# A change to a kernel

A Trainium2 kernel in raw Bass. Each change is traced through the code before it is run; then its result is given, and at the end why.

## The inputs

From the reference program:

~~~python
kernel_name = 'mk_perceiver_d1_seqx_r4_5c6122'
~~~

The reference program's inputs, by name, type and shape:

~~~text
x: float32 [8, 64, 256]
ctx_1024: float32 [8, 1601, 256]
L0_xattn_Wq: float32 [256, 256]
L0_xattn_bq: float32 [256]
L0_xattn_Wk: float32 [256, 256]
L0_xattn_bk: float32 [256]
L0_xattn_Wv: float32 [256, 256]
L0_xattn_bv: float32 [256]
L0_xattn_Wo: float32 [256, 256]
L0_xattn_bo: float32 [256]
L0_attn_key: float32 [4, 512, 256]
L0_attn_value: float32 [4, 512, 256]
L0_attn_in_proj_weight: float32 [768, 256]
L0_attn_out_proj_weight: float32 [256, 256]
L0_ffn_Wg: float32 [256, 8]
L0_ffn_bg: float32 [8]
L0_ffn_W1: float32 [8, 256, 1024]
L0_ffn_b1: float32 [8, 1024]
L0_ffn_W2: float32 [8, 1024, 256]
L0_ffn_b2: float32 [8, 256]
~~~

## The kernel

This version passes the check below. Parts that the changes do not touch are left out, as marked.

~~~python
from contextlib import ExitStack
import concourse.bass as bass
from concourse import mybir
F32 = mybir.dt.float32
F32R = mybir.dt.float32r
BF16 = mybir.dt.bfloat16
ACT = mybir.ActivationFunctionType
ALU = mybir.AluOpType
AX = mybir.AxisListType
P = 128
B, Q, D = 8, 64, 256
S = 1601
H, DK = 16, 16
DC = D // P
HG = P // DK
G = H // HG
PAIRS = HG // 2
TOK = B * Q
TT = TOK // P
KT = -(-S // P)
ROWS = [min(P, S - P * k) for k in range(KT)]
CW = 402
CH = [0, 400, 800, S - CW]
NC = len(CH)
EDGE = [0] + [c + CW for c in CH]
ROW_TILES = 2
RT = P // ROW_TILES
RH = HG // ROW_TILES
E, HID = 8, 1024
HC = HID // P
EPS = 1e-5
SCALE = 0.25
FAR = -1e30
STEPS = 2 * KT
CONST_DMAS, LATE_DMAS = 2, 6
CONSTS_MADE = 4
RING = 5
TILE_LINKS = 23
K_UNITS = G * NC
PIECES = 4
PIECE = DC * HID // PIECES
K_AT = {k: [k] for k in range(K_UNITS)}
V_AT = {2: [0, 1]} | {k: [k - 1] for k in range(3, KT)}
def in_order(counts):
    return {k: range(sum(n for j, n in counts.items() if j < k), sum(n for j, n in counts.items() if j <= k))
            for k in counts}
M_PAIRS = K_UNITS * PAIRS // ROW_TILES
M_AT = in_order({1: 2, 2: 1, 3: 2, 4: 1, 5: 2, 6: 2, 7: 1, 8: 2, 9: 2, 10: 1})
SPLIT_AT = {2: (1, 3), 6: (2, 0), 8: (2, 1), 10: (2, 2)}
FIRST_K = {0: [0, 1], 1: [2, 3], 2: [4, 5], 3: [6, 7]}
FIRST_V = {1: [0], 2: [1], 3: [2, 3], 4: [4, 5], 5: [6, 7], 6: [8, 9], 7: [10], 8: [11]}
FIRST_M = in_order({1: 2, 2: 2, 3: 3, 4: 3, 5: 2, 6: 2, 7: 2})
FIRST_SPLIT = {0: [(0, 0), (0, 1)], 1: [(0, 2)], 2: [(0, 3)], 5: [(1, 0)], 7: [(1, 1)], 8: [(1, 2)]}
FIRST_STEPS = 10
SHIFT_AT = KT - 1
LAST_V_AT = 1
CHAIN_AT = {3: ["y1"], 5: ["xt1"], 6: ["qk", "v"], 8: ["s0"], 10: ["st00", "st01"], 12: ["s1"], 13: ["st10", "st11"],
            15: ["o0"], 16: ["o1"], 19: ["y2"], 21: ["xt2"], 22: ["router"], 24: ["gt"], 25: ["b2"]}
CHAIN_AT_LAST = {2: ["y1"], 4: ["xt1"], 5: ["qk", "v"], 7: ["s0"], 8: ["st00", "st01"], 10: ["s1"],
                 11: ["st10", "st11"], 12: ["o0", "o1"], 14: ["y2"], 16: ["xt2"], 17: ["router"], 19: ["gt"],
                 20: ["b2"]}
CHAIN_ALONE = {0: ["y1"], 2: ["xt1"], 3: ["qk", "v"], 5: ["s0", "s1"], 6: ["st00", "st01"], 7: ["st10", "st11"],
               8: ["o0"], 9: ["o1"], 11: ["y2"], 13: ["xt2"], 14: ["router"], 16: ["gt"], 17: ["b2"]}
SPLIT_W_AT = [5, 6, 7, 8, 9, 10, 11, 12]
FIRST_EXPERT_AT = [1, 2, 4, 7, 8, 10, 11, 12]
HALF = TT // 2
AFTER_WEIGHING = {"V", "VL"}
def both_tiles(pairs):
    return [("M", ROW_TILES * u + r) for u in pairs for r in range(ROW_TILES)]
READ_BY_ACT = {"v", "V", "VL", "X", "xt1", "qk", "st00", "st01", "st10", "st11", "xt2", "router", "gt"}
class Units:
    def __init__(self, before, batch_after, chain, own=True, after_shift=len(V_AT[SHIFT_AT])):
        chain = chain or {}
        self.chain = chain
        self.after_shift = after_shift
        self.before = before
        self.at = {}
        self.ahead = {}
        order = []
        for s in range(STEPS):
            bi, k = divmod(s, KT)
            self.ahead[s], row = step_units(k, own, batch_after > bi, chain.get(s, []))
            self.at[s] = []
            for kind, u in row:
                self.at[s].append((len(order), kind, u))
                order.append(kind)
        self.by_act = [k in READ_BY_ACT for k in order]
    def counts(self, n):
        a = sum(self.by_act[:n])
        return n, a, n - a
    def total(self):
        return self.counts(len(self.by_act))
    def wait_filled(self, eng, sem, n):
        eng.wait_ge(sem, self.before[0] + n + 1)
    def wait_read_act(self, eng, by_act, kind):
        n = next(n for s in range(STEPS) for n, k, _ in self.at[s] if k == kind)
        eng.wait_ge(by_act, self.before[1] + self.counts(n + 1)[1])
    def wait_shift(self, eng, by_act, bi):
        if bi == 0:
            eng.wait_ge(by_act, self.before[1] - self.after_shift)
        else:
            n = max(n for s in range(KT) for n, kind, _ in self.at[s] if kind == "X")
            eng.wait_ge(by_act, self.before[1] + self.counts(n + 1)[1])
    def wait_keys(self, eng, by_dve, bi):
        if bi == 0:
            eng.wait_ge(by_dve, self.before[2])
        else:
            n = max(n for s in range(KT) for n, kind, _ in self.at[s] if kind == "K")
            eng.wait_ge(by_dve, self.before[2] + self.counts(n + 1)[2])
    def wait_free(self, eng, by_act, by_dve, n):
        if n < RING:
            if n == 0 and not (isinstance(self.before[1], int) and self.before[1] == 0):
                eng.wait_ge(by_act, self.before[1])
                eng.wait_ge(by_dve, self.before[2])
            return
        a, d = self.counts(n - RING + 1)[1:]
        if self.by_act[n - RING]:
            eng.wait_ge(by_act, self.before[1] + a)
        else:
            eng.wait_ge(by_dve, self.before[2] + d)
def alternate(a, b):
    row = []
    while a or b:
        row += a[:1] + b[:1]
        a, b = a[1:], b[1:]
    return row
def step_units(k, own, following, chain):
    m = both_tiles(M_AT.get(k, [])) if following else []
    if following and k == SHIFT_AT:
        m = [("X", g) for g in range(G)]
    others = [("K", u) for u in K_AT.get(k, [])] if following else []
    others += [(c, 0) for c in chain]
    row = m + others
    ahead = len(m[:ROW_TILES])
    row += [("VL", KT - 1)] if own and k == LAST_V_AT else []
    row += [("V", u) for u in V_AT.get(k, [])] if following else []
    return ahead, row
def unit_of_max(u):
    c, rest = divmod(u, G * PAIRS)
    g, rest = divmod(rest, PAIRS)
    i, r = divmod(rest, ROW_TILES)
    width = EDGE[c + 1] - EDGE[c]
    return c, g, r * (PAIRS // ROW_TILES) + i, width + width % 2
def add(a, b, times=1):
    return tuple(x + times * y for x, y in zip(a, b))
def runs():
    prologue = Units((0, 0, 0), 0, None, False)
    order = []
    for s in range(FIRST_STEPS):
        others = [("K", u) for u in FIRST_K.get(s, [])] + [("V", u) for u in FIRST_V.get(s, [])]
        row = alternate([[o] for o in others], [both_tiles([u]) for u in FIRST_M.get(s, [])])
        row = [u for part in row for u in part]
        if s == FIRST_STEPS - 1:
            row = [("X", g) for g in range(G)]
        prologue.at[s] = [(len(order) + i, *r) for i, r in enumerate(row)]
        order += [kind for kind, _ in row]
    prologue.by_act = [k in READ_BY_ACT for k in order]
    first = Units(prologue.total(), 2, None, after_shift=0)
    start = add(first.before, first.total())
    middle_total = Units(start, 2, CHAIN_AT).total()
    def middle(t):
        return Units(add(start, middle_total, t - 1), 2, CHAIN_AT)
    last = Units(add(start, middle_total, TT - 2), 1, CHAIN_AT_LAST)
    tail = Units(add(last.before, last.total()), 0, CHAIN_ALONE, False)
    return prologue, first, middle, last, tail
PROLOGUE, FIRST, MIDDLE, LAST, TAIL = runs()
def perceiver_kernel(nc, x, ctx_t, w_t, wg_t, biases, bo_row, bg_row, w1, b1, w2, b2, eye, masks, causal, out):
    stack = ExitStack()
    with stack:
        def sem(name):
            return stack.enter_context(nc.semaphore(name))
        def sb(name, shape, dt=F32, where=stack):
            return where.enter_context(nc.sbuf_tensor(name, shape, dt))
# ... lines 174 to 179 left out
        unused = sb("unused", [P, 1])
        mask_sb = sb("mask_sb", [P, HG + 2])
        row_mask = sb("row_mask", [P, RH])
        bias_sb = sb("bias_sb", [P, 3, DC])
        bo_sb = sb("bo_sb", [1, D])
# ... lines 185 to 206 left out
        v2 = sb("v2", [P, D])
        qbd2 = sb("qbd2", [P, G, HG, Q])
        masked = sb("masked", [P, G * PAIRS, Q])
        own = masked[:, 0:2 * G, :]
# ... lines 211 to 225 left out
        with attn:
# ... lines 227 to 235 left out
            k_hi, k_lo = [], []
            for i in range(2):
                k_hi.append(sb(f"k_hi{i}", [P, G, S], F32R, attn))
                k_lo.append(sb(f"k_lo{i}", [P, G, S], F32R, attn))
            v_sb = sb("v_sb", [P, KT * D], F32, attn)
            probs = sb("probs", [P, 2, G * 512], F32, attn)
            prob_sum = sb("prob_sum", [P, G * 512], F32, attn)
            qbd_hi = sb("qbd_hi", [P, 2, G, RH, Q], F32R, attn)
            qbd_lo = sb("qbd_lo", [P, 2, G, RH, Q], F32R, attn)
            maxes = sb("maxes", [P, G * PAIRS, NC], F32, attn)
            neg_max = sb("neg_max", [P, G * PAIRS], F32, attn)
            shift = sb("shift", [P, G * PAIRS, P], BF16, attn)
            shift_rows = sb("shift_rows", [P, 2, G, 512], BF16, attn)
            w_raw = sb("w_raw", [P, 2, DC, D], F32, attn)
            xn_all = sb("xn_all", [P, TT, D], F32, attn)
            xn_all_t = sb("xn_all_t", [P, DC, TOK], F32, attn)
        moe = ExitStack()
        with moe:
            raw_0 = sb("raw_0", [P, 2, DC * HID], F32, moe)
            w_hi_0 = sb("w_hi_0", [P, 2, DC * HID], F32R, moe)
            w_lo_0 = sb("w_lo_0", [P, 2, DC * HID], F32R, moe)
            h_raw = sb("h_raw", [P, 2, TOK], F32, moe)
            h_hi = sb("h_hi", [P, 4, TOK], F32R, moe)
            h_lo = sb("h_lo", [P, 4, TOK], F32R, moe)
            qbd2_alone = sb("qbd2_alone", [P, G, HG, Q], F32, moe)
            shift2_alone = sb("shift2_alone", [P, G * PAIRS, P], BF16, moe)
            raw_sb = [raw_0, sb("raw_1", [P, 2, DC * HID], F32, moe)]
            w_hi = [w_hi_0, sb("w_hi_1", [P, 2, DC * HID], F32R, moe)]
            w_lo = [w_lo_0, sb("w_lo_1", [P, 2, DC * HID], F32R, moe)]
        bank = stack.enter_context(nc.psum_tensor("bank", [P, 8, 512], F32))
        UNIT, O = ROW_TILES, 7
        consts_in = sem("consts_in")
        late_in = sem("late_in")
        kv_weights_in = sem("kv_weights_in")
        weights_in = sem("weights_in")
        x_in = sem("x_in")
        ctx_in = [sem(f"ctx_in{i}") for i in range(2)]
        consts_made = sem("consts_made")
        exponent_made = sem("exponent_made")
        kv_weights_split = sem("kv_weights_split")
        stats_ready = sem("stats_ready")
        rstd_ready = sem("rstd_ready")
        xn_ready = sem("xn_ready")
        xt_psum = sem("xt_psum")
        xt_ready = sem("xt_ready")
        q_psum = sem("q_psum")
        q_hi_done = sem("q_hi_done")
        q_split = sem("q_split")
        bo_psum = sem("bo_psum")
        qbd_ready = sem("qbd_ready")
        ctx_hi_done = sem("ctx_hi_done")
        ctx_lo_done = sem("ctx_lo_done")
        filled = sem("filled")
        read_act = sem("read_act")
        read_dve = sem("read_dve")
        k_hi_done = sem("k_hi_done")
        shift_ready = sem("shift_ready")
        scores_done = sem("scores_done")
        exp_done = sem("exp_done")
        pv_done = sem("pv_done")
        summed = sem("summed")
# ... lines 297 to 319 left out
        def chunk_of_all(e, c):
            return (e + 1) * HC + c
        def is_first(b):
            return isinstance(b, int) and b == 0
        def sum_probabilities(engine, eng, b, k, s):
            n = b * KT + k
            eng.wait_ge(exp_done, n + 1)
            if k == 0:
                if not is_first(b):
                    eng.wait_ge(denom_done, b)
                acc = zero[:, 0:1].broadcast_to([P, G * 512])
            else:
                eng.wait_ge(summed, n)
                acc = prob_sum[0:ROWS[k], :]
            engine.tensor_tensor(prob_sum[0:ROWS[k], :], probs[0:ROWS[k], s % 2, :], acc[0:ROWS[k]],
                                 ALU.add).then_inc(summed, 1)
        @block.sync
        def _(sp):
            sp.dma_start(x_all[:, :, :], x).then_inc(x_in, 16)
            def load(b, c):
                if not (is_first(b) and c < 2):
                    sp.wait_ge(ctx_lo_done, b * NC + c - 1)
                sp.dma_start(ctx_raw[:, c % 2, :, 0:EDGE[c + 1] - EDGE[c]],
                             ctx_t[b, :, :, EDGE[c]:EDGE[c + 1]]).then_inc(ctx_in[c % 2], 16)
            def load_expert(e, i):
                sp.dma_start(raw_sb[i][:, 0], w1[e]).then_inc(w_in[i], 16)
                sp.dma_start(raw_sb[i][:, 1], w2[e]).then_inc(w_in[i], 16)
# ... lines 347 to 374 left out
        def _(pool):
# ... lines 376 to 378 left out
            nc.gpsimd.memset(ones_f[:, :], 1.0).then_inc(consts_made, 1)
            pool.dma_start(mask_sb[:, :], masks).then_inc(weights_in, 16)
            pool.dma_start(w_sb[:, 0], w_t[:, 0]).then_inc(weights_in, 16)
            pool.dma_start(w_sb[:, 1:6], w_t[:, 1:6]).then_inc(weights_in, 16)
            pool.wait_ge(exponent_made, 1)
            def inverse_root(n, width=1):
                pool.wait_ge(stats_ready, n)
                nc.gpsimd.tensor_tensor(rstd[:, 0:width], var_eps[:, 0:width], neg_half[:, 0:width],
                                        ALU.pow).then_inc(rstd_ready, 1)
# ... lines 388 to 390 left out
            def tile(t, more, chain):
                for s in range(STEPS):
                    bi, k = divmod(s, KT)
                    b = 2 * t + bi
                    if not more == bi == 1:
                        sum_probabilities(nc.gpsimd, pool, b, k, s)
                    if "y1" in chain.get(s, []):
                        inverse_root(2 * t)
                    if "y2" in chain.get(s, []):
                        inverse_root(2 * t + 1)
# ... lines 401 to 407 left out
        def _(act):
            def split_hi(b, c):
                act.wait_ge(ctx_in[c % 2], 16 * (2 * b + c // 2 + 1))
                nc.scalar.activation(ctx_hi[:, :, EDGE[c]:EDGE[c + 1]], ctx_raw[:, c % 2, :, 0:EDGE[c + 1] - EDGE[c]],
                                     ACT.Copy).then_inc(ctx_hi_done, 1)
            def unit(units, n, kind, u, t, b, parity):
                if kind == "M" or kind in ("y1", "s0", "s1", "o0", "o1", "y2", "b2"):
                    return
                src = bank[:, UNIT + n % RING, :]
                units.wait_filled(act, filled, n)
                if kind == "K":
# ... lines 419 to 421 left out
                elif kind in ("V", "VL"):
                    nc.scalar.activation(v_sb[0:ROWS[u], u * D:u * D + D], src[0:ROWS[u], 0:D],
                                         ACT.Copy).then_inc(read_act, 1)
                elif kind == "X":
# ... lines 426 to 437 left out
                elif kind.startswith("st"):
                    bi, g = int(kind[2]), int(kind[3])
                    rows = slice(bi * Q, bi * Q + Q)
                    nc.scalar.activation(probs2[rows, g * 512:g * 512 + 512], src[rows, :], ACT.Exp)\
                        .then_inc(read_act, 1)
                elif kind == "xt2":
# ... lines 444 to 448 left out
                elif kind == "router":
                    act.wait_ge(negmax_ready, t + 1)
                    nc.scalar.activation(logits[:, :], src[:, 0:E], ACT.Exp, bias=row_max[:, :],
                                         accum_out=row_sum[:, :]).then_inc(read_act, 1)
                elif kind == "gt":
                    nc.scalar.activation(gates_t[:, :], src[0:E, 0:P], ACT.Copy).then_inc(read_act, 1)
            def step(units, s, t, b, parity):
                for late in (False, True):
                    for n, kind, u in units.at[s]:
                        if (kind in AFTER_WEIGHING) == late and not (kind == "X" and units is not PROLOGUE):
                            unit(units, n, kind, u, t, b, parity)
            def prepare(k):
                for b, c in FIRST_SPLIT.get(k, []) if k else []:
                    split_hi(b, c)
                step(PROLOGUE, k, 0, 0, 0)
# ... lines 464 to 467 left out
            act.wait_ge(xt_psum, 1)
            nc.scalar.activation(xn_all_t[:, :, :], bank[:, 0:DC, :], ACT.Copy).then_inc(xt_ready, 1)
            prepare(0)
            act.wait_ge(q_psum, 1)
            for g in range(G):
                nc.scalar.activation(q_hi[:, :, g, :], bank[:, g, :].rearrange("p (b q) -> p b q", b=B),
                                     ACT.Identity, bias=bias_sb[:, 0, g:g + 1]).then_inc(q_hi_done, 1)
            for k in range(1, FIRST_STEPS):
                prepare(k)
            def split_w(i, count, j):
                w, part = divmod(j, PIECES)
                if j == 0:
                    act.wait_ge(w_in[i], count)
                at = slice(part * PIECE, part * PIECE + PIECE)
                nc.scalar.activation(w_hi[i][:, w, at], raw_sb[i][:, w, at], ACT.Copy).then_inc(w_hi_done, 1)
            def gelu(e, c, n, at, width, wait):
                act.wait_ge(h_psum, n + 1)
                if wait:
                    act.wait_ge(h_split, n - 1)
                nc.scalar.activation(h_raw[:, c % 2, 0:width], bank[:, at, 0:width],
                                     ACT.Gelu, bias=b1_sb[:, bass.ds(e, 1), c:c + 1].rearrange("p a b -> p (a b)"))\
                    .then_inc(h_ready, 1)
            def tile(t, units, more):
                for s in range(STEPS):
                    bi, k = divmod(s, KT)
                    b = 2 * t + bi
                    n = b * KT + k
                    if k == SHIFT_AT:
                        for m, kind, u in units.at[s][:units.ahead[s]]:
                            unit(units, m, kind, u, t - 1, b + 1, (bi + 1) % 2)
                    act.wait_ge(scores_done, n + 1)
                    if not (is_first(b) and k < 2):
                        act.wait_ge(pv_done, n - 1)
                        act.wait_ge(summed, n - 1)
                    nc.scalar.activation(probs[0:ROWS[k], s % 2, :].rearrange("p (g n) -> p g n", g=G),
                                         bank[0:ROWS[k], 0:ROW_TILES, :], ACT.Exp,
                                         scale=SCALE).then_inc(exp_done, 1)
                    step(units, s, t - 1, b + 1, (bi + 1) % 2)
                    if more == bi == 1 and k in SPLIT_W_AT:
                        split_w(0, 32, SPLIT_W_AT.index(k))
                    if k in SPLIT_AT and (more == 2 or more > bi and SPLIT_AT[k][0] == 1):
                        split_hi(b + SPLIT_AT[k][0], SPLIT_AT[k][1])
            tile(0, FIRST, 2)
            with act.Fori(1, TT - 1) as t:
                tile(t, MIDDLE(t), 2)
            tile(TT - 1, LAST, 1)
            act.wait_ge(late_in, LATE_DMAS * 16)
            for s in range(STEPS):
                for m, kind, u in TAIL.at[s]:
                    unit(TAIL, m, kind, u, TT - 1, B, 0)
                if s in FIRST_EXPERT_AT:
                    c = FIRST_EXPERT_AT.index(s)
                    gelu(0, c, c, c % 2, HALF * P, c >= 2)
            def experts(p, more):
                for i in range(2):
                    e = 2 * p + i
                    for c in range(HC):
                        gelu(e, c, chunk_of_all(e, c), c % 4, HALF * P if is_first(p) and i == 0 else TOK, True)
                        if i == 0 or more:
                            if c == PIECES and not (is_first(p) and i == 0):
                                act.wait_ge(y_chunk, chunk_of_all(e, 0))
                            split_w((i + 1) % 2, 32 * (p + 1 + i), c)
            experts(0, True)
            with act.Fori(1, E // 2 - 1) as p:
                experts(p, True)
            experts(E // 2 - 1, False)
        @block.vector
        def _(dve):
            links = [0, 0]
            def link(ins):
                links[0] += 1
                ins.then_inc(dve_step, 1)
                dve.wait_ge(dve_step, links[1] + links[0])
            def statistics(src, at=0):
                link(nc.vector.bn_stats(stats[:, at, :], src))
                nc.vector.memset(unused[:, :], 0.0)
                link(nc.vector.bn_aggr(mean_var[:, at, :], stats[:, at, :]))
            def normalize(dst, src, n, done, at=0):
                dve.wait_ge(rstd_ready, n)
                nc.vector.tensor_scalar(dst, src, mean_var[:, at, 0:1], rstd[:, at:at + 1], ALU.subtract,
                                        ALU.mult).then_inc(done, 1)
            def split_lo(b, c):
                dve.wait_ge(ctx_hi_done, b * NC + c + 1)
                nc.vector.tensor_tensor(ctx_lo[:, :, EDGE[c]:EDGE[c + 1]], ctx_raw[:, c % 2, :, 0:EDGE[c + 1] - EDGE[c]],
                                        ctx_hi[:, :, EDGE[c]:EDGE[c + 1]].bitcast(F32),
                                        ALU.subtract).then_inc(ctx_lo_done, 1)
            def own_heads(src, read, count):
                both = src.rearrange("p (w s q) -> p w s q", w=2 * G, s=2)
                link(nc.vector.tensor_scalar(odd, both[:, :, 1, :], mask_sb[:, HG + 1:HG + 2], None, ALU.mult))
                nc.vector.scalar_tensor_tensor(out=own, in0=both[:, :, 0, :], scalar=mask_sb[:, HG:HG + 1],
                                               in1=odd, op0=ALU.mult, op1=ALU.add).then_inc(read, 1)
                dve.wait_ge(read, count)
            def divide_heads(dst, done):
                link(nc.vector.reciprocal(own[:, G:2 * G, :], own[:, G:2 * G, :]))
                nc.vector.tensor_tensor(dst, own[:, 0:G, :], own[:, G:2 * G, :], ALU.mult).then_inc(done, 1)
            def on_diagonal(dst, values, done):
                nc.vector.tensor_tensor(dst, ident[:, :].unsqueeze(1).broadcast_to([P, G * PAIRS, P]),
                                        values.unsqueeze(2).broadcast_to([P, G * PAIRS, P]), ALU.mult).then_inc(done, 1)
            def spread_own_queries(bi, dst):
                nc.vector.tensor_tensor(
                    dst[:, :, :, :], q2_t[:, :, bi * Q:bi * Q + Q].unsqueeze(2).broadcast_to([P, G, HG, Q]),
                    mask_sb[:, 0:HG].unsqueeze(1).unsqueeze(3).broadcast_to([P, G, HG, Q]),
                    ALU.mult).then_inc(qbd2_ready, 1)
            def spread_queries(b, parity):
                mask = row_mask[:, :].unsqueeze(1).unsqueeze(3).broadcast_to([P, G, RH, Q])
                for part, dst in ((q_hi, qbd_hi), (q_lo, qbd_lo)):
                    values = part[:, bass.ds(b, 1)].rearrange("p b g q -> p (b g) q").bitcast(F32)
                    ins = nc.vector.tensor_tensor(dst[:, parity], values.unsqueeze(2).broadcast_to([P, G, RH, Q]),
                                                  mask, ALU.mult)
                ins.then_inc(qbd_ready, 1)
            def unit(units, n, kind, u, t, b, parity):
                src = bank[:, UNIT + n % RING, :]
                if kind == "K":
                    c, g = divmod(u, G)
                    dve.wait_ge(k_hi_done, b * K_UNITS + u + 1)
                    nc.vector.scalar_tensor_tensor(
                        out=k_lo[parity][:, g, EDGE[c]:EDGE[c + 1]], in0=src[:, EDGE[c] - CH[c]:CW],
                        scalar=bias_sb[:, 1, g:g + 1], in1=k_hi[parity][:, g, EDGE[c]:EDGE[c + 1]].bitcast(F32),
                        op0=ALU.add, op1=ALU.subtract).then_inc(read_dve, 1)
                elif kind == "router":
                    units.wait_filled(dve, filled, n)
# ... lines 589 to 601 left out
                elif kind in ("y1", "y2"):
                    x_tile = x_all[:, bass.ds(t, 1), :].rearrange("p a n -> p (a n)")
                    nc.vector.tensor_tensor(x1[:, :], src[:, 0:D], x_tile if kind == "y1" else x1[:, :],
                                            ALU.add).then_inc(read_dve, 1)
                elif kind in ("s0", "s1"):
                    nc.vector.tensor_tensor(masked[:, :, :], src.rearrange("p (n k) -> p n k", k=Q),
                                            causal_sb[:, :].unsqueeze(1).broadcast_to([P, G * PAIRS, Q]),
                                            ALU.add).then_inc(read_dve, 1)
                elif kind in ("o0", "o1"):
                    bi = int(kind[1])
                    own_heads(src, read_dve, units.before[2] + units.counts(n + 1)[2])
                    divide_heads(o2_t[:, :, bi * Q:bi * Q + Q], o2_ready)
                elif kind == "b2":
                    x_tile = x_all[:, bass.ds(t, 1), :].rearrange("p a n -> p (a n)")
                    nc.vector.tensor_tensor(x_tile, x1[:, :], src[:, 0:D], ALU.add).then_inc(read_dve, 1)
                    nc.vector.memset(unused[:, :], 0.0).then_inc(tile_done, 1)
            def after_units(units, s, *kinds):
                for n, kind, _ in units.at[s]:
# ... lines 620 to 623 left out
                    if kind in ("y1", "y2"):
                        statistics(x1[:, :])
                        nc.vector.tensor_scalar(var_eps[:, 0:1], mean_var[:, 0, 1:2], EPS, None,
                                                ALU.add).then_inc(stats_ready, 1)
                    elif kind in ("s0", "s1"):
                        link(nc.vector.tensor_reduce(neg_max2[:, :], masked[:, :, :], AX.X, ALU.max, negate=True))
                        on_diagonal((shift2_alone if units is TAIL and kind == "s1" else shift2)[:, :, :],
                                    neg_max2[:, :], shift2_ready)
            def route(units, t):
                units.wait_read_act(dve, read_act, "router")
                link(nc.vector.reciprocal(row_sum[:, :], row_sum[:, :]))
                link(nc.vector.tensor_scalar(logits[:, :], logits[:, :], row_sum[:, :], None, ALU.mult))
                mine = logits[:, :].unsqueeze(2).broadcast_to([P, E, E])
                other = logits[:, :].unsqueeze(1).broadcast_to([P, E, E])
                link(nc.vector.tensor_tensor(above[:, :, :], other, mine, ALU.is_gt))
                link(nc.vector.tensor_tensor(ties[:, :, :], other, mine, ALU.is_equal))
                link(nc.vector.tensor_tensor(ties[:, :, :], ties[:, :, :], earlier[:, :, :], ALU.mult))
                link(nc.vector.tensor_tensor(above[:, :, :], above[:, :, :], ties[:, :, :], ALU.add))
                link(nc.vector.tensor_reduce(rank[:, :], above[:, :, :], AX.X, ALU.add))
                nc.vector.scalar_tensor_tensor(out=gate_tile[:, :], in0=rank[:, :], scalar=1.5, in1=logits[:, :],
                                               op0=ALU.is_lt, op1=ALU.mult).then_inc(gates_ready, 1)
# ... lines 645 to 663 left out
            for t in range(TT):
                statistics(x_all[:, t, :], t)
            nc.vector.tensor_scalar(var_eps[:, :], mean_var[:, :, 1], EPS, None, ALU.add).then_inc(stats_ready, 1)
            dve.wait_ge(kv_weights_in, 16)
            for w, hi, lo in ((0, wk_hi, wk_lo), (1, wv_hi, wv_lo)):
                link(nc.vector.tensor_copy(hi[:, :, :], w_raw[:, w]))
                nc.vector.tensor_tensor(lo[:, :, :], w_raw[:, w], hi[:, :, :].bitcast(F32),
                                        ALU.subtract).then_inc(kv_weights_split, 1)
            for t in range(TT):
                normalize(xn_all[:, t, :], x_all[:, t, :], 1, xn_ready, t)
            dve.wait_ge(consts_in, CONST_DMAS * 16)
            nc.vector.tensor_copy(ident_bf[:, :], ident[:, :]).then_inc(consts_made, 1)
            def find_shift():
                link(nc.vector.tensor_reduce(neg_max[:, :], maxes[:, :, :], AX.X, ALU.max, negate=True))
                on_diagonal(shift[:, :, :], neg_max[:, :], shift_ready)
            def prepare(k):
                for b, c in FIRST_SPLIT.get(k, []):
                    split_lo(b, c)
                if k == FIRST_STEPS - 1:
                    dve.wait_ge(read_dve, PROLOGUE.total()[2])
                    find_shift()
                for n, kind, u in PROLOGUE.at[k]:
                    unit(PROLOGUE, n, kind, u, 0, 0, 0)
            prepare(0)
            for g in range(G):
                dve.wait_ge(q_hi_done, g + 1)
                nc.vector.scalar_tensor_tensor(
                    out=q_lo[:, :, g, :], in0=bank[:, g, :].rearrange("p (b q) -> p b q", b=B),
                    scalar=bias_sb[:, 0, g:g + 1], in1=q_hi[:, :, g, :].bitcast(F32), op0=ALU.add,
                    op1=ALU.subtract).then_inc(q_split, 1)
            dve.wait_ge(weights_in, 48)
            link(nc.vector.tensor_tensor(row_mask[:, :], mask_sb[:, 0:RH], mask_sb[:, RH:HG], ALU.add))
            dve.wait_ge(q_split, G)
            spread_queries(0, 0)
            for k in range(1, FIRST_STEPS):
                prepare(k)
            dve.wait_ge(late_in, LATE_DMAS * 16)
            nc.vector.tensor_copy(causal_bf[:, :], causal_sb[:, :])
            link(nc.vector.memset(earlier[:, :, :], 0.0))
            for e in range(1, E):
                nc.vector.memset(earlier[:, e, 0:e], 1.0)
            dve.wait_ge(bo_psum, 1)
            link(nc.vector.tensor_tensor(bo_all[:, :], bank[0:1, O, 0:D], bo_sb[:, :], ALU.add))
            def split_w(i, n, j):
                w, part = divmod(j, PIECES)
                at = slice(part * PIECE, part * PIECE + PIECE)
                dve.wait_ge(w_hi_done, n + 1)
                nc.vector.tensor_tensor(w_lo[i][:, w, at], raw_sb[i][:, w, at], w_hi[i][:, w, at].bitcast(F32),
                                        ALU.subtract).then_inc(w_split, 1)
            def tile(t, units, more, chain):
                for s in range(STEPS):
                    bi, k = divmod(s, KT)
                    b = 2 * t + bi
                    if more == bi == 1:
                        sum_probabilities(nc.vector, dve, b, k, s)
                    if k == 0 and more > bi:
                        if not is_first(b):
                            dve.wait_ge(scores_done, b * KT)
                        spread_queries(b + 1, (bi + 1) % 2)
                    if k == 1 and not is_first(b):
                        dve.wait_ge(denom_done, b)
                        at = (bi + 1) % 2 * Q
                        own_heads(bank[:, O, :], o_read, b)
                    if k == SHIFT_AT - 1 and more > bi:
                        n = max(n for j in range(s) for n, kind, _ in units.at[j] if kind == "M")
# ... lines 729 to 750 left out
            dve.wait_ge(denom_done, B)
            own_heads(bank[:, O, :], o_read, B)
            divide_heads(o_t[:, :, Q:2 * Q], o_ready)
            def gated_sum(e, first, last, at):
                for t in range(first, last):
                    ins = nc.vector.scalar_tensor_tensor(
                        out=x_all[:, t, :], in0=bank[:, at + t // 2, (t % 2) * D:(t % 2) * D + D],
                        scalar=gates[:, t, bass.ds(e, 1)], in1=x_all[:, t, :], op0=ALU.mult, op1=ALU.add)
                ins.then_inc(y_taken, 1)
            def split_h(c, n, width, wait):
                dve.wait_ge(h_ready, n + 1)
                if wait:
                    dve.wait_ge(y_chunk, n - 3)
                link(nc.vector.tensor_copy(h_hi[:, c % 4, 0:width], h_raw[:, c % 2, 0:width]))
                nc.vector.tensor_tensor(h_lo[:, c % 4, 0:width], h_raw[:, c % 2, 0:width],
                                        h_hi[:, c % 4, 0:width].bitcast(F32), ALU.subtract).then_inc(h_split, 1)
# ... lines 767 to 779 left out
            def experts(p, more):
                for i in range(2):
                    e = 2 * p + i
                    half = is_first(p) and i == 0
                    for c in range(HC):
                        split_h(c, chunk_of_all(e, c), HALF * P if half else TOK, True)
                        if i == 0 or more:
                            split_w((i + 1) % 2, (e + 1) * 2 * PIECES + c, c)
                        if c == 2 and not half:
                            dve.wait_ge(y_chunk, chunk_of_all(e, 0))
                            gated_sum(e - 1, HALF if is_first(p) else 0, TT, 4 + 2 * ((i + 1) % 2))
# ... lines 791 to 802 left out
        def _(pe):
            def split_product(dst, pairs, start=True, stop=True, **more):
                n = 0
                for (a_hi, a_lo), (b_hi, b_lo) in pairs:
                    for lhs, rhs in ((a_hi, b_hi), (a_hi, b_lo), (a_lo, b_hi)):
                        n += 1
                        last = nc.tensor.matmul(dst, lhs, rhs, start=(start and n == 1),
                                                stop=(stop and n == 3 * len(pairs)), **more)
                return last
            def weigh_heads(dst_bank, at, lhs, p_rows, start, stop, place):
                for g in range(G):
                    for j in range(PAIRS):
                        m = place(g, j)
                        ins = nc.tensor.matmul(dst_bank[32 * j:32 * j + 32, (at + g) * P:(at + g + 1) * P], lhs(g, j),
                                               p_rows[:, m * P:(m + 1) * P],
                                               start=(start and g == 0), stop=stop, skip_group_check=True)
                return ins
            def by_group(g, j):
                return g * PAIRS + j
            def by_row_tile(g, j):
                r, i = divmod(j, PAIRS // ROW_TILES)
                return (r * G + g) * (PAIRS // ROW_TILES) + i
            def transposes(dst):
                for c in range(DC):
                    ins = nc.tensor.transpose(dst[:, c * P:c * P + P], xn[:, c * P:c * P + P], ident[:, :])
                return ins
            def unit(units, n, kind, u, t, b, parity):
# ... lines 830 to 850 left out
                elif kind == "M":
# ... lines 852 to 857 left out
                    ins = nc.tensor.matmul(dst[:, 0:width],
                                           qbd_hi[rows, parity, g, 2 * i:2 * i + 2, :].rearrange("p s q -> p (s q)"),
                                           k_hi[parity][rows, g, EDGE[c + 1] - width:EDGE[c + 1]],
                                           start=True, stop=True)
                elif kind == "y1":
                    pe.wait_ge(o_ready, 2 * t + 2)
                    for g in range(G):
                        nc.tensor.matmul(dst[:, 0:D], o_t[:, g, :], w_sb[:, 1, g, :], start=(g == 0), stop=False)
                    ins = nc.tensor.matmul(dst[:, 0:D], ones_f[0:1, :], bo_all[:, :], start=False, stop=True)
                elif kind == "xt1":
                    pe.wait_ge(xn1_ready, t + 1)
                    ins = transposes(dst)
                elif kind == "qk":
                    units.wait_read_act(pe, read_act, "xt1")
                    for w in range(2):
                        for g in range(G):
                            for c in range(DC):
                                ins = nc.tensor.matmul(dst[:, (w * G + g) * P:(w * G + g + 1) * P],
                                                       w_sb[:, 2 + w, c, g * P:g * P + P], xn_t[:, c, :],
                                                       start=(c == 0), stop=(c == DC - 1))
                elif kind == "v":
                    for c in range(DC):
                        ins = nc.tensor.matmul(dst[:, 0:D], xn_t[:, c, :], w_sb[:, 4, c, :], start=(c == 0),
                                               stop=(c == DC - 1))
                elif kind in ("s0", "s1"):
# ... lines 883 to 886 left out
                    for g in range(G):
                        for j in range(PAIRS):
                            m = g * PAIRS + j
                            ins = nc.tensor.matmul(dst[:, m * Q:m * Q + Q],
                                                   own_queries[:, g, 2 * j:2 * j + 2, :].rearrange("p s q -> p (s q)"),
                                                   k2_t[:, g, bi * Q:bi * Q + Q], start=True, stop=True)
                elif kind.startswith("st"):
# ... lines 894 to 896 left out
                    own_queries, shifts = (qbd2_alone, shift2_alone) if units is TAIL and bi else (qbd2, shift2)
                    nc.tensor.matmul(half, k2_t[:, g, bi * Q:bi * Q + Q], own_queries[:, g].rearrange("p h q -> p (h q)"),
                                     start=True, stop=False)
                    nc.tensor.matmul(half, ones_bf[:, 0:Q],
                                     shifts[:, g * PAIRS:(g + 1) * PAIRS].rearrange("p j c -> p (j c)"),
                                     start=False, stop=False)
                    ins = nc.tensor.matmul(half, causal_bf[:, :], ident_bf[:, :].unsqueeze(1).broadcast_to([P, PAIRS, P]),
                                           start=False, stop=True)
                elif kind in ("o0", "o1"):
                    bi = int(kind[1])
                    rows = slice(bi * Q, bi * Q + Q)
                    units.wait_read_act(pe, read_act, f"st{bi}1")
                    nc.tensor.matmul(dst[:, 0:E], ones_bf[:, :], ident_bf[:, 0:E], start=True, stop=True)
                    weigh_heads(dst, 0, lambda g, j: v2[rows, g * P + 32 * j:g * P + 32 * j + 32], probs2[rows, :],
                                True, True, by_group)
                    ins = weigh_heads(dst, G, lambda g, j: ones_f[rows, 0:32], probs2[rows, :], False, True,
                                      by_group)
                elif kind == "y2":
                    pe.wait_ge(o2_ready, 2 * (t + 1))
                    for g in range(G):
                        ins = nc.tensor.matmul(dst[:, 0:D], o2_t[:, g, :], w_sb[:, 5, g, :], start=(g == 0),
                                               stop=(g == G - 1))
                elif kind == "xt2":
                    pe.wait_ge(xn2_ready, t + 1)
                    ins = transposes(dst)
                elif kind == "router":
                    units.wait_read_act(pe, read_act, "xt2")
                    for c in range(DC):
                        nc.tensor.matmul(dst[:, 0:E], xn_t[:, c, :], wg_sb[:, c, :], start=(c == 0), stop=False)
                    ins = nc.tensor.matmul(dst[:, 0:E], ones_f[0:1, :], bg_sb[:, :], start=False, stop=True)
                elif kind == "gt":
                    pe.wait_ge(gates_ready, t + 1)
                    ins = nc.tensor.transpose(dst[0:E, 0:P], gate_tile[:, :], ident[:, :])
                elif kind == "b2":
                    units.wait_read_act(pe, read_act, "gt")
                    ins = nc.tensor.matmul(dst[:, 0:D], gates_t[:, :], b2_sb[:, :], start=True, stop=True)
                ins.then_inc(filled, 1)
            def scores(units, b, bi, k):
                n = b * KT + k
                rows = ROWS[k]
                if not (is_first(b) and k == 0):
                    pe.wait_ge(exp_done, n)
                if k == 0:
                    units.wait_shift(pe, read_act, bi)
                    units.wait_keys(pe, read_dve, bi)
                keys = slice(k * P, k * P + rows)
                for g in range(G):
                    for part in range(4):
                        for r in range(ROW_TILES):
                            at = slice(RT * r, RT * r + RT)
                            if part < 3:
                                stays = (k_hi, k_hi, k_lo)[part][bi][at, g, keys]
                                moves = (qbd_hi, qbd_lo, qbd_hi)[part][at, bi, g].rearrange("p h q -> p (h q)")
                            else:
                                stays = ones_bf[at, 0:rows]
                                moves = shift_rows[at, bi, g, r * RH * Q:(r + 1) * RH * Q]
                            ins = nc.tensor.matmul(bank[0:rows, r, g * RH * Q:(g + 1) * RH * Q], stays, moves,
                                                   start=(part == 0), stop=(part == 3))
                ins.then_inc(scores_done, 1)
            def weigh(b, bi, k):
                n = b * KT + k
                buf = (KT * bi + k) % 2
                pe.wait_ge(exp_done, n + 1)
                if k == 0 and not is_first(b):
                    pe.wait_ge(o_read, b)
                rows = slice(0, ROWS[k])
                weigh_heads(bank[:, O, :], 0, lambda g, j: v_sb[rows, k * D + g * P + 32 * j:k * D + g * P + 32 * j + 32],
                            probs[rows, buf, :], k == 0, k == KT - 1, by_row_tile).then_inc(pv_done, 1)
            def denominators(b):
                pe.wait_ge(summed, (b + 1) * KT)
                weigh_heads(bank[:, O, :], G, lambda g, j: ones_f[:, 0:32], prob_sum[:, :], False, True,
                            by_row_tile).then_inc(denom_done, 1)
            def prepare(k):
                for n, kind, u in PROLOGUE.at[k]:
                    unit(PROLOGUE, n, kind, u, 0, 0, 0)
            pe.wait_ge(consts_in, CONST_DMAS * 16)
            pe.wait_ge(consts_made, CONSTS_MADE)
            pe.wait_ge(xn_ready, TT)
            for t in range(TT):
                for c in range(DC):
                    ins = nc.tensor.transpose(bank[:, c, t * P:t * P + P], xn_all[:, t, c * P:c * P + P], ident[:, :])
            ins.then_inc(xt_psum, 1)
            pe.wait_ge(kv_weights_split, 2)
            prepare(0)
            pe.wait_ge(weights_in, 48)
            pe.wait_ge(xt_ready, 1)
            for g in range(G):
                for c in range(DC):
                    ins = nc.tensor.matmul(bank[:, g, :], w_sb[:, 0, c, g * P:g * P + P], xn_all_t[:, c, :],
                                           start=(c == 0), stop=(c == DC - 1))
            ins.then_inc(q_psum, 1)
            for c in range(DC):
                ins = nc.tensor.matmul(bank[0:1, O, 0:D], bias_sb[:, 2, c:c + 1], w_sb[:, 1, c, :], start=(c == 0),
                                       stop=(c == DC - 1))
            ins.then_inc(bo_psum, 1)
            for k in range(1, FIRST_STEPS):
                prepare(k)
            def tile(t, units):
                for s in range(STEPS):
                    bi, k = divmod(s, KT)
                    b = 2 * t + bi
                    if k == 2:
                        weigh(b, bi, 0)
                    for n, kind, u in units.at[s][:units.ahead[s]]:
                        unit(units, n, kind, u, t - 1, b + 1, (bi + 1) % 2)
                    scores(units, b, bi, k)
                    if k == 1 and not is_first(b):
                        denominators(b - 1)
                    for n, kind, u in units.at[s][units.ahead[s]:]:
                        if kind not in AFTER_WEIGHING:
                            unit(units, n, kind, u, t - 1, b + 1, (bi + 1) % 2)
# ... lines 1008 to 1021 left out
            def hidden(i, c, at, first, last):
                w = [part[i][:, 0, :].rearrange("p (d n) -> p d n", d=DC) for part in (w_hi, w_lo)]
                cols, toks = slice(c * P, c * P + P), slice(first * P, last * P)
                split_product(bank[:, at, 0:(last - first) * P],
                              [((w[0][:, d, cols], w[1][:, d, cols]), (xn2_hi[:, d, toks], xn2_lo[:, d, toks]))
                               for d in range(DC)]).then_inc(h_psum, 1)
            def output(i, c, n, at, first, last):
                pe.wait_ge(h_split, n + 1)
                cols = slice(c * D, c * D + D)
                for t in range(first, last):
                    toks = slice((t - first) * P, (t - first) * P + P)
                    ins = split_product(bank[:, at + t // 2, (t % 2) * D:(t % 2) * D + D],
                                        [((h_hi[:, c % 4, toks], h_lo[:, c % 4, toks]),
                                          (w_hi[i][:, 1, cols], w_lo[i][:, 1, cols]))],
                                        start=(c == 0 and t % 2 == 0), stop=(c == HC - 1), skip_group_check=True)
                ins.then_inc(y_chunk, 1)
# ... lines 1038 to 1080 left out
def kernel(**a):
# ... lines 1082 to 1084 left out
    def t(w):
        w = np.asarray(w)
        return w.T.reshape(DC, P, -1).transpose(1, 0, 2)
# ... lines 1088 to 1109 left out
    for name, v in arrays.items():
        v = np.ascontiguousarray(v)
        feeds["in_" + name] = v
        args.append(nc.dram_tensor("in_" + name, v.shape, mybir.dt.from_np(v.dtype), kind="ExternalInput").ap())
    out = nc.dram_tensor("result", (P, TT, D), F32, kind="ExternalOutput").ap()
# ... lines 1115 to 1118 left out
~~~

## The check

Each version is built for the chip and then run in the instruction-level simulator with its race detector on. The run must end, and the outputs must be finite and agree with the reference within bounds. A version can fail by a data race, a semaphore race, a deadlock, NaN or inf, wrong values, a read of memory that it has not written, or a refusal by the build. The simulator fills memory that was never written with NaN and refuses most reads of bytes that still belong to an earlier tile.

## Change 1, to the kernel above

~~~diff
--- before.py
+++ after.py
@@ -23,7 +23,7 @@
 CH = [0, 400, 800, S - CW]
 NC = len(CH)
 EDGE = [0] + [c + CW for c in CH]
-ROW_TILES = 2
+ROW_TILES = 1
 RT = P // ROW_TILES
 RH = HG // ROW_TILES
 E, HID = 8, 1024
@@ -45,11 +45,11 @@
     return {k: range(sum(n for j, n in counts.items() if j < k), sum(n for j, n in counts.items() if j <= k))
             for k in counts}
 M_PAIRS = K_UNITS * PAIRS // ROW_TILES
-M_AT = in_order({1: 2, 2: 1, 3: 2, 4: 1, 5: 2, 6: 2, 7: 1, 8: 2, 9: 2, 10: 1})
+M_AT = in_order({1: 4, 2: 2, 3: 4, 4: 2, 5: 4, 6: 4, 7: 2, 8: 4, 9: 4, 10: 2})
 SPLIT_AT = {2: (1, 3), 6: (2, 0), 8: (2, 1), 10: (2, 2)}
 FIRST_K = {0: [0, 1], 1: [2, 3], 2: [4, 5], 3: [6, 7]}
 FIRST_V = {1: [0], 2: [1], 3: [2, 3], 4: [4, 5], 5: [6, 7], 6: [8, 9], 7: [10], 8: [11]}
-FIRST_M = in_order({1: 2, 2: 2, 3: 3, 4: 3, 5: 2, 6: 2, 7: 2})
+FIRST_M = in_order({1: 4, 2: 4, 3: 6, 4: 6, 5: 4, 6: 4, 7: 4})
 FIRST_SPLIT = {0: [(0, 0), (0, 1)], 1: [(0, 2)], 2: [(0, 3)], 5: [(1, 0)], 7: [(1, 1)], 8: [(1, 2)]}
 FIRST_STEPS = 10
 SHIFT_AT = KT - 1
@@ -131,7 +131,7 @@
     others = [("K", u) for u in K_AT.get(k, [])] if following else []
     others += [(c, 0) for c in chain]
     row = m + others
-    ahead = len(m[:ROW_TILES])
+    ahead = len(m[:2])
     row += [("VL", KT - 1)] if own and k == LAST_V_AT else []
     row += [("V", u) for u in V_AT.get(k, [])] if following else []
     return ahead, row
@@ -263,7 +263,7 @@
             w_hi = [w_hi_0, sb("w_hi_1", [P, 2, DC * HID], F32R, moe)]
             w_lo = [w_lo_0, sb("w_lo_1", [P, 2, DC * HID], F32R, moe)]
         bank = stack.enter_context(nc.psum_tensor("bank", [P, 8, 512], F32))
-        UNIT, O = ROW_TILES, 7
+        UNIT, O = G, 7
         consts_in = sem("consts_in")
         late_in = sem("late_in")
         kv_weights_in = sem("kv_weights_in")
@@ -500,7 +500,7 @@
                         act.wait_ge(pv_done, n - 1)
                         act.wait_ge(summed, n - 1)
                     nc.scalar.activation(probs[0:ROWS[k], s % 2, :].rearrange("p (g n) -> p g n", g=G),
-                                         bank[0:ROWS[k], 0:ROW_TILES, :], ACT.Exp,
+                                         bank[0:ROWS[k], 0:G, :], ACT.Exp,
                                          scale=SCALE).then_inc(exp_done, 1)
                     step(units, s, t - 1, b + 1, (bi + 1) % 2)
                     if more == bi == 1 and k in SPLIT_W_AT:
@@ -692,7 +692,7 @@
                     scalar=bias_sb[:, 0, g:g + 1], in1=q_hi[:, :, g, :].bitcast(F32), op0=ALU.add,
                     op1=ALU.subtract).then_inc(q_split, 1)
             dve.wait_ge(weights_in, 48)
-            link(nc.vector.tensor_tensor(row_mask[:, :], mask_sb[:, 0:RH], mask_sb[:, RH:HG], ALU.add))
+            link(nc.vector.tensor_copy(row_mask[:, :], mask_sb[:, 0:RH]))
             dve.wait_ge(q_split, G)
             spread_queries(0, 0)
             for k in range(1, FIRST_STEPS):
@@ -950,7 +950,7 @@
                             else:
                                 stays = ones_bf[at, 0:rows]
                                 moves = shift_rows[at, bi, g, r * RH * Q:(r + 1) * RH * Q]
-                            ins = nc.tensor.matmul(bank[0:rows, r, g * RH * Q:(g + 1) * RH * Q], stays, moves,
+                            ins = nc.tensor.matmul(bank[0:rows, g, :], stays, moves,
                                                    start=(part == 0), stop=(part == 3))
                 ins.then_inc(scores_done, 1)
             def weigh(b, bi, k):
~~~

### Trace

1. The diff, hunk by hunk.
 - `ROW_TILES` 2 to 1: RT becomes 128, RH 8, M_PAIRS 32. `qbd_hi` and `qbd_lo` grow to [128,2,2,8,64], `row_mask` to [128,8]. `both_tiles`, `unit_of_max`, `by_row_tile` and `scores` change through the constant.
 - `M_AT`, `FIRST_M`: every count doubled.
 - `ahead = len(m[:2])`, `UNIT, O = G, 7` and the exp read `0:G` put 2 where the constant used to give 2.
 - `row_mask` becomes a copy of `mask_sb[:, 0:RH]`.
 - The score output becomes `bank[0:rows, g, :]`.

2. Do the M counts still cover all units? `M_AT` gives 4+2+4+2+4+4+2+4+4+2 = 32. `FIRST_M` gives 4+4+6+6+4+4+4 = 32. The old sums were 16 pairs with two units each, and `both_tiles` now emits one unit per u. Step 1 held M0..M3 before and holds M0..M3 now; step 2 of the middle tile holds M4, M5 both ways. In `unit_of_max`, u = 0 gives c 0, g 0, pair 0; u = 13 gives c 1, g 1, pair 1; u = 31 gives c 3, g 1, pair 3. Each (c, g, pair) occurs once, so `maxes` is fully covered.

3. Does `ahead` or the ring move? `m[:2]` is the old slice, and in step 12 `m` is the two X units. UNIT is 2 and RING is 5, so units use banks 2 to 6; scores use 0 and 1, O is 7. FIRST, MIDDLE, LAST and TAIL rows are item for item the old ones, so `before` and the read counts stay equal.

4. The prologue does change order: `alternate` used to place two M units after each other unit, now one. Step 1 was K2, M0, M1, K3, M2, M3, V0 and is now K2, M0, K3, M1, V0, M2, M3. Can this close a cycle? ScalarE takes K units first and V units late; `others` lists K before V, so no V precedes a K of its step. PE and VectorE walk `PROLOGUE.at[k]` in list order. `wait_free` derives its target from the same list: unit n waits for unit n-5, whichever engine reads it. M0..M7 need chunk 0, whose K0 and K1 are in step 0; M8..M13 in step 3 need chunk 1, whose K2 and K3 are in step 1; M14 and M15 end it and M16..M19 in step 4 need chunk 2, from step 2; M24..M31 in steps 6 and 7 need K6 and K7, from step 3. A producer lies in an earlier step each time. `FIRST_SPLIT` is unchanged, and VectorE's `split_lo` still precedes the units of its step. No cycle appears; PE's own waits in an M unit are partly left out (unit).

5. Are the query blocks masked correctly? `mask_sb` has HG + 2 = 10 columns, and `spread_own_queries` uses `mask_sb[:, 0:HG]` as the eight head masks. `mask_sb[:, 0:RH]` is now those same eight columns. The old sum folded heads h and h+4 because a half of the rows held four heads. The new copy is [128,8] to [128,8], fp32, in SBUF. It follows `dve.wait_ge(weights_in, 48)`, which all three gpsimd loads, masks included, must reach. `link` increments `dve_step` once and waits, so `spread_queries(0, 0)` reads a landed `row_mask`, and the link count stays one.

6. `spread_queries` writes `dst[:, parity]` [128,2,8,64] from two broadcast views of that shape. The product is q on the head's own 16 partitions and zero elsewhere. Can it overwrite queries being read? At k == 0 it waits `scores_done >= b * KT`; for b = 3 that is 39, all scores of batches 0 to 2, which read the parity being replaced. TensorE matmuls complete in program order according to the Trainium skill's TensorE page, so the M units of that parity, issued earlier, are done as well.

7. The M matmul takes `qbd_hi[rows, parity, g, 2 * i:2 * i + 2, :]`. RH is 8, so i up to 3 reads heads 6 and 7, inside the tensor. The line that sets `rows` and `i` is left out (unit); with `PAIRS // ROW_TILES` = 4 it should give the whole partition range.

8. Scores. r is only 0, `at` is 0:128. For step k = 0: stays [128,128], moves [128,512], output bank g, columns 0:512, exactly one 2 KiB bank. At k = 12 rows = 65. Four matmuls per bank: start on part 0, stop on part 3. Does the second group's start harm the first? Group 0 owns bank 0 and group 1 bank 1, and the PSUM page limits what a first matmul clears to its own bank and quadrants. Both operands contract over 128 rows with zeros for foreign heads, so splitting or joining halves gives the same products.

9. The shift term is the suspicious place. Before, `ones_bf[at]` summed 64 rows of `shift_rows`, and the top half read columns 0:256, the bottom 256:512. Now 128 rows of all 512 columns are summed. Are the newly read quarters written, and scaled for 128 rows? The X unit's matmul and copy are left out (unit). A factor written with RT follows the constant. Softmax cancels a common shift per query, so a wrong factor would matter only through range; an unwritten quarter would matter much more. No printed line shows either fault.

10. Exp and weighing. ScalarE reads `bank[0:rows, 0:2, :]` into `probs` as g*512 + n. `by_row_tile` with r = 0, i = j gives m = g*4 + j, so columns g*512 + j*128 hold heads 2j and 2j+1 of group g. The V columns `g * P + 32 * j` are the same heads. `denominators` uses the same place function. Old and new layouts each agree with their reader. `scores` waits `exp_done >= n` before rewriting banks 0 and 1; the probs buffers keep their `pv_done` and `summed` waits.

11. Space. The two qbd tensors add 4096 bytes each, `row_mask` 16. Printed attention tensors: k 51232, v 13312, probs and sum 12288, qbd 16384, maxes and neg_max 160, shift and rows 6144, w_raw, xn_all and xn_all_t 12288: 111808. Context, weight and query splits, lines left out, come to roughly 48432 by their uses, and the base tensors to about 52 KB, if `odd` is the other half of `masked`. That is near 212500 of about 212800 bytes. The total cannot be formed exactly; it leaves a real risk of refusal, but no proven overflow.

12. Does the growth move something under the expert buffers? They sum to 124928 bytes from the place where the attention tensors begin. The attention tensors before `qbd_hi` come to about 48432 + 51232 + 13312 + 12288 = 125264 bytes and did not change, so the overlaps in use stay as they were.

13. Forecast: counts, layouts, masks, banks and waits agree after the change. The riskiest new access is the full read of `shift_rows` across 128 partitions, whose writer is unseen; the score bank is closed by `bank[0:rows, g, :]` with `pe.wait_ge(exp_done, n)`. The remaining danger is SBUF space, a build refusal if the left-out tensors are slightly larger. A pass is more likely.

Verdict before the run: it passes the check (chance of passing: 69 in 100).

### Result

The version passed the check. It also gave the right result on a Trainium2 chip.

## Why change 1 passed

A near version read memory that it had not written, or went out of bounds:

~~~text
RuntimeError: Attempt to read data for sbuf tensor maxes (id: 73) accessed memory that's partially uninitialized
~~~

From that version to this one:

~~~diff
--- before.py
+++ after.py
@@ -46,9 +46,9 @@
             for k in counts}
 M_PAIRS = K_UNITS * PAIRS // ROW_TILES
-M_AT = in_order({1: 2, 2: 1, 3: 2, 4: 1, 5: 2, 6: 2, 7: 1, 8: 2, 9: 2, 10: 1})
+M_AT = in_order({1: 4, 2: 2, 3: 4, 4: 2, 5: 4, 6: 4, 7: 2, 8: 4, 9: 4, 10: 2})
 SPLIT_AT = {2: (1, 3), 6: (2, 0), 8: (2, 1), 10: (2, 2)}
 FIRST_K = {0: [0, 1], 1: [2, 3], 2: [4, 5], 3: [6, 7]}
 FIRST_V = {1: [0], 2: [1], 3: [2, 3], 4: [4, 5], 5: [6, 7], 6: [8, 9], 7: [10], 8: [11]}
-FIRST_M = in_order({1: 2, 2: 2, 3: 3, 4: 3, 5: 2, 6: 2, 7: 2})
+FIRST_M = in_order({1: 4, 2: 4, 3: 6, 4: 6, 5: 4, 6: 4, 7: 4})
 FIRST_SPLIT = {0: [(0, 0), (0, 1)], 1: [(0, 2)], 2: [(0, 3)], 5: [(1, 0)], 7: [(1, 1)], 8: [(1, 2)]}
 FIRST_STEPS = 10
@@ -132,5 +132,5 @@
     others += [(c, 0) for c in chain]
     row = m + others
-    ahead = len(m[:ROW_TILES])
+    ahead = len(m[:2])
     row += [("VL", KT - 1)] if own and k == LAST_V_AT else []
     row += [("V", u) for u in V_AT.get(k, [])] if following else []
~~~

The easiest place to break is the number of max units. `both_tiles` makes `ROW_TILES` units per listed u, so at `ROW_TILES = 1` the lists must name 32. `unit_of_max` needs u from 0 to 31 (4 chunks, 2 groups, 4 pairs). The new `M_AT` and `FIRST_M` each sum to 32.

In the near version both lists sum to 16 while `both_tiles` emits one unit each. That gives M0 to M15, where `divmod(u, G * PAIRS)` yields only chunks 0 and 1. So the part of `maxes` ([P, 8, 4]) for chunks 2 and 3 would have no writer; the writing line is not printed. The message names `maxes` as "partially uninitialized". The reader is likely `tensor_reduce(neg_max[:, :], maxes[:, :, :], ...)` in `find_shift`, first reached from the prologue. In the starting kernel 16 entries times `ROW_TILES = 2` gave the same 32.

The near version's other hunk sets `ahead` to 1. It leaves no M unit out, so it does not explain this message, but it would be a second fault: in step 12 ScalarE takes only `units.at[s][:units.ahead[s]]`, and `step` skips `X` outside the prologue, so the second X unit would never be read. The deciding rule is in the code: every u below 32 must be listed once. The message confirms it. The mask copy, the score bank per group and the `by_row_tile` layout also agree.

The trace in hindsight. The forecast was right. Step 2 decided it: it recounted both lists to 32 and showed each chunk, group and pair once, which is what the near version lacked. Step 6 is partly false: "all scores of batches 0 to 2, which read the parity being replaced". For b = 3 the target is parity 0, read by batches 0 and 2; batch 1 reads parity 1. The wait at 39 still covers them.

Steps 7 and 9 met left-out lines. Steps 11 and 12 rested on guessed sizes, such as 48432 bytes and about 52 KB. The pass settles the doubts over space and over unwritten parts of `shift_rows`. The chip gave the right result too.

To carry over. When a tiling constant multiplies the entries of a hand-written schedule, recount the units each list emits after the change, in the prologue as well as in the steady loop, and check that they cover every index of the buffer a later reduction reads whole.
